# A change to a kernel

A Trainium2 kernel in Tile. Each change is traced through the code before it is run; then its result is given, and at the end why.

## The kernel

This version passes the check below.

~~~python
from contextlib import ExitStack
import numpy as np
import concourse.bass as bass
import concourse.tile as tile
from concourse import mybir
from concourse.masks import make_identity
from concourse._compat import with_exitstack
F32 = mybir.dt.float32
BF16 = mybir.dt.bfloat16
I32 = mybir.dt.int32
AF = mybir.ActivationFunctionType
ALU = mybir.AluOpType
AX = mybir.AxisListType
PSUM = bass.MemoryType.PSUM
P = 128
IB = 512
TB = IB // P
WB = 2 * IB
OWN = 704
LN_EPS = 1e-5
ALPHA = 0.2
E_MAX = 60.0
GAP = 64.0
@with_exitstack
def adj_resnorm_d4(ctx: ExitStack, tc: tile.TileContext, x_in, xT_in, adj, adjT, w0g, w0gT, a0, w1a, b1a,
                   w1b, b1b, w2, w2T, att_src, att_dst, b2, w3s, w3n, out):
    nc = tc.nc
    N, F = x_in.shape
    NT = N // P
    NB = N // IB
    NW = N // WB
    HID = w1a.shape[2]
    HH = HID // P
    H = att_src.shape[1]
    FO = F // H
    const = ctx.enter_context(tc.tile_pool(name="const", bufs=1))
    state = ctx.enter_context(tc.tile_pool(name="state", bufs=1))
    small = ctx.enter_context(tc.tile_pool(name="small", bufs=3))
    def load_const(src, shape, name):
        t = const.tile(shape, F32, name=name)
        nc.scalar.dma_start(t, src)
        return t
    x = state.tile([P, NT, F], F32, name="x")
    xT = state.tile([P, N], F32, name="xT")
    W0T = load_const(w0gT, [P, F], "W0T")
    A0 = load_const(a0, [P, 2], "A0")
    W0 = load_const(w0g, [P, F], "W0")
    for g in range(NB):
        nc.scalar.dma_start(xT[:, g * IB:(g + 1) * IB], xT_in[:, g * IB:(g + 1) * IB])
    B1A = load_const(b1a, [P, HH], "B1A")
    B1B = load_const(b1b, [P, 1], "B1B")
    W2 = load_const(w2, [P, F], "W2")
    ATS = load_const(att_src.rearrange("o h f -> (h f) o"), [P, 1], "ATS")
    ATD = load_const(att_dst.rearrange("o h f -> (h f) o"), [P, 1], "ATD")
    B2R = load_const(b2.to_broadcast([P, F]), [P, F], "B2R")
    W2S = const.tile([P, F + H], F32, name="W2S")
    nc.scalar.dma_start(W2S[:, 0:F], w2T)
    W3 = const.tile([P, 2, F], F32, name="W3")
    nc.scalar.dma_start(W3[:, 0, :], w3n)
    nc.scalar.dma_start(W3[:, 1, :], w3s)
    nc.scalar.dma_start(x, x_in.rearrange("(t p) f -> p t f", p=P))
    ident = const.tile([P, P], F32, name="ident")
    make_identity(nc, ident)
    nc.gpsimd.tensor_tensor(W3[:, 1, :], W3[:, 1, :], ident, ALU.add)
    ones = const.tile([P, 1], F32, name="ones")
    nc.vector.memset(ones, 1.0)
    rdeg = const.tile([P, NT], F32, name="rdeg")
    mv = const.tile([P, NT, 2], F32, name="mv")
    es = const.tile([P, NT, H], F32, name="es")
    cs = const.tile([P, NT, H], F32, name="cs")
    flag = const.tile([1, 1], I32, name="flag")
    def chunk(pool, src, ib, c):
        t = pool.tile([P, TB, IB], F32, name="chunk")
        nc.sync.dma_start(
            t, src[c * IB:(c + 1) * IB, ib * IB:(ib + 1) * IB].rearrange("(k p) i -> p k i", p=P))
        return t
    def transpose4(pool, name, src):
        p = pool.tile([P, TB, P], F32, name=name)
        for k in range(TB):
            nc.tensor.transpose(p[:, k, :], src(k), ident)
        return p
    def stats(r, t):
        st = small.tile([P, 6], F32, name="st")
        nc.vector.bn_stats(st, r)
        nc.vector.bn_aggr(mv[:, t, :], st)
    def normalize(r, g, on_act=False):
        tb = slice(g * TB, (g + 1) * TB)
        s = small.tile([P, TB], F32, name="rstd")
        nc.vector.tensor_scalar_add(s, mv[:, tb, 1], LN_EPS)
        nc.scalar.activation(s, s, AF.Sqrt)
        nc.vector.reciprocal(s, s)
        if on_act:
            m = small.tile([P, TB], F32, name="mean")
            nc.vector.scalar_tensor_tensor(m, mv[:, tb, 0], -1.0, s, op0=ALU.mult, op1=ALU.mult)
        for k in range(TB):
            if on_act:
                nc.scalar.activation(r[:, k, :], r[:, k, :], AF.Identity, bias=m[:, k:k + 1], scale=s[:, k:k + 1])
            else:
                nc.vector.tensor_scalar(r[:, k, :], r[:, k, :], mv[:, g * TB + k, 0:1], s[:, k:k + 1],
                                        op0=ALU.subtract, op1=ALU.mult)
    def normalize_x(g, pool, name):
        normalize(x[:, g * TB:(g + 1) * TB, :], g)
        p = transpose4(pool, name, lambda k: x[:, g * TB + k, :])
        nc.scalar.copy(xT[:, g * IB:(g + 1) * IB], p.rearrange("p k i -> p (k i)"))
    def layer0_general(ps_acc, ps_tr, ps_mm):
        nc.scalar.dma_start(xT, xT_in)
        nc.scalar.dma_start(x, x_in.rearrange("(t p) f -> p t f", p=P))
        with tc.tile_pool(name="g0", bufs=1) as l0:
            hw = state.tile([P, NT, F], F32, name="hw", tag="v")
            ep = l0.tile([P, N], F32, name="ep")
            em = l0.tile([P, N], F32, name="em")
            with tc.tile_pool(name="g0a", bufs=2) as l0a, tc.tile_pool(name="g0ld", bufs=4) as ld:
                u = l0a.tile([P, NT, 2], F32, name="u", bufs=1)
                for g in range(NB):
                    blk = slice(g * IB, (g + 1) * IB)
                    pT = ps_acc.tile([P, IB], F32, name="pacc")
                    nc.tensor.matmul(pT, W0, xT[:, blk], start=True, stop=True)
                    hwT = l0a.tile([P, IB], F32, name="hwT")
                    nc.scalar.copy(hwT, pT)
                    pn = ps_mm.tile([P, TB, F], F32, name="pmm")
                    for k in range(TB):
                        nc.tensor.matmul(pn[:, k, :], xT[:, g * IB + k * P:g * IB + (k + 1) * P], W0,
                                         start=True, stop=True)
                    nc.vector.tensor_copy(hw[:, g * TB:(g + 1) * TB, :], pn)
                    pu = ps_tr.tile([P, TB, 2], F32, name="ptr")
                    for k in range(TB):
                        nc.tensor.matmul(pu[:, k, :], hwT[:, k * P:(k + 1) * P], A0, start=True, stop=True)
                    nc.vector.tensor_copy(u[:, g * TB:(g + 1) * TB, :], pu)
                up = l0a.tile([P, NT, 2, 3], BF16, name="up", bufs=1)
                un = l0a.tile([P, NT, 2, 3], BF16, name="un", bufs=1)
                for part in range(3):
                    nc.vector.tensor_copy(up[:, :, :, part], u)
                    if part < 2:
                        nc.vector.tensor_sub(u, u, up[:, :, :, part])
                for s in range(2):
                    nc.vector.tensor_copy(un[:, :, s, :], up[:, :, 1 - s, :])
                sel = l0a.tile([6, 2, P], F32, name="sel", bufs=1)
                nc.vector.memset(sel, 0.0)
                nc.vector.memset(sel[0:3, 0, :], 1.0)
                nc.vector.tensor_scalar(sel[:, 1, :], sel[:, 0, :], -1.0, 1.0, op0=ALU.mult, op1=ALU.add)
                for ib in range(NB):
                    pe = ps_acc.tile([6, IB], F32, name="pacc")
                    for c in range(NB):
                        a = chunk(ld, adjT, ib, c)
                        pos = l0a.tile([P, TB, IB], BF16, name="pos")
                        neg = l0a.tile([P, TB, IB], BF16, name="neg")
                        nc.vector.tensor_scalar(pos, a, 0.0, None, op0=ALU.is_gt)
                        nc.vector.tensor_scalar(neg, a, 0.0, None, op0=ALU.is_lt)
                        for k in range(TB):
                            jt = c * TB + k
                            nc.tensor.matmul(pe, up[:, jt].rearrange("p s t -> p (s t)"), pos[:, k, :],
                                             start=jt == 0, stop=False)
                            nc.tensor.matmul(pe, un[:, jt].rearrange("p s t -> p (s t)"), neg[:, k, :],
                                             start=False, stop=jt == NT - 1)
                    parts = l0a.tile([6, IB], F32, name="parts")
                    nc.scalar.copy(parts, pe)
                    for s, e in ((0, ep), (1, em)):
                        pb = ps_mm.tile([P, IB], F32, name="pmm")
                        nc.tensor.matmul(pb, sel[:, s, :], parts, start=True, stop=True)
                        blk = e[:, ib * IB:(ib + 1) * IB]
                        nc.scalar.copy(blk, pb)
                        nc.vector.scalar_tensor_tensor(blk, blk, ALPHA, blk, op0=ALU.mult, op1=ALU.max)
                lo = l0a.tile([P, 2], F32, name="lo", bufs=1)
                nc.vector.tensor_reduce(lo[:, 0:1], ep, AX.X, ALU.min)
                nc.vector.tensor_reduce(lo[:, 1:2], em, AX.X, ALU.min)
                nc.vector.tensor_tensor(lo[:, 0:1], lo[:, 0:1], lo[:, 1:2], ALU.min)
                for e in (ep, em):
                    nc.vector.tensor_scalar(e, e, lo[:, 0:1], GAP, op0=ALU.subtract, op1=ALU.add)
            with tc.tile_pool(name="g0r", bufs=2) as l0r:
                for t in range(NT):
                    a = l0r.tile([P, N], F32, name="arow")
                    nc.sync.dma_start(a, adj[t * P:(t + 1) * P, :])
                    s = l0r.tile([P, N], F32, name="s")
                    m = small.tile([P, 1], F32, name="m")
                    mq = small.tile([P, 4], F32, name="mq")
                    nc.vector.scalar_tensor_tensor(s, a, 0.0, ep, op0=ALU.is_gt, op1=ALU.mult)
                    for h in range(4):
                        q = slice(h * N // 4, (h + 1) * N // 4)
                        sn = l0r.tile([P, N // 4], F32, name="sn")
                        nc.vector.scalar_tensor_tensor(sn, a[:, q], 0.0, em[:, q], op0=ALU.is_lt, op1=ALU.mult)
                        nc.vector.tensor_tensor_reduce(s[:, q], s[:, q], sn, 1.0, 0.0, ALU.add, ALU.max,
                                                       accum_out=mq[:, h:h + 1])
                    nc.vector.tensor_reduce(m, mq, AX.X, ALU.max)
                    nc.vector.tensor_scalar_mul(m, m, -1.0)
                    z = small.tile([P, 1], F32, name="zr")
                    nc.scalar.activation(s, s, AF.Exp, bias=m, accum_out=z)
                    nc.vector.reciprocal(z, z)
                    nc.vector.tensor_mul(s, s, a)
                    gT = l0r.tile([P, NT, P], F32, name="gT", bufs=1)
                    po = ps_acc.tile([P, F], F32, name="pacc")
                    for g in range(NB):
                        p = transpose4(ps_tr, "ptr", lambda k: s[:, (g * TB + k) * P:(g * TB + k + 1) * P])
                        nc.scalar.copy(gT[:, g * TB:(g + 1) * TB, :], p)
                    for jt in range(NT):
                        nc.tensor.matmul(po, gT[:, jt, :], hw[:, jt, :], start=jt == 0, stop=jt == NT - 1)
                    nc.vector.scalar_tensor_tensor(x[:, t, :], po, z, x[:, t, :], op0=ALU.mult, op1=ALU.add)
                    stats(x[:, t, :], t)
            for g in range(NB):
                normalize_x(g, ps_tr, "ptr")
    def layer0(ld, ps_acc, ps_tr, ps_mm):
        with tc.tile_pool(name="l0", bufs=1) as l0, tc.tile_pool(name="l0w", bufs=2) as l0w, \
                tc.tile_pool(name="ps_den", bufs=2, space=PSUM) as ps_den:
            hw = state.tile([P, NT, F], F32, name="hw", tag="v")
            numT = state.tile([P, N], F32, name="numT", tag="yn")
            u = l0.tile([P, NT, 2], F32, name="u")
            both = l0.tile([P, NT, 32], BF16, name="both")
            xp = l0.tile([P, NT, 32], BF16, name="xp")
            e = l0.tile([P, NT], F32, name="e")
            xe = l0.tile([P, NT], F32, name="xe")
            den = l0.tile([P, NT], F32, name="den")
            bad = l0.tile([P, NB * NB + 2], F32, name="bad")
            sel = l0.tile([P, 2], F32, name="sel")
            nc.vector.memset(both, 0.0)
            nc.vector.memset(xp, 0.0)
            for col in range(2):
                nc.vector.tensor_reduce(sel[:, col:col + 1],
                                        ident.rearrange("p (q c) -> p q c", q=4)[:, :, 3 * col:3 * col + 3],
                                        AX.XY, ALU.add)
            def split3(dst, col, v):
                for part in range(3):
                    nc.vector.tensor_copy(dst[:, :, col + part], v)
                    if part < 2:
                        nc.vector.tensor_sub(v, v, dst[:, :, col + part])
            WA = l0.tile([P, F + 2], F32, name="WA")
            pw = ps_mm.tile([P, 2], F32, name="pmm")
            nc.tensor.matmul(pw, W0T, A0, start=True, stop=True)
            nc.vector.tensor_copy(WA[:, 0:F], W0)
            nc.vector.tensor_copy(WA[:, F:F + 2], pw)
            for g in range(NB):
                tb = slice(g * TB, (g + 1) * TB)
                for half in range(2):
                    two = slice(g * TB + 2 * half, g * TB + 2 * half + 2)
                    pn = ps_mm.tile([P, 2, F + 2], F32, name="pmm")
                    for k in range(2):
                        t = g * TB + 2 * half + k
                        nc.tensor.matmul(pn[:, k, :], xT[:, t * P:(t + 1) * P], WA, start=True, stop=True)
                    nc.vector.tensor_copy(u[:, two, :], pn[:, :, F:F + 2])
                    nc.scalar.copy(hw[:, two, :], pn[:, :, 0:F])
                split3(both[:, tb, :], 0, u[:, tb, 0])
            def masks(a):
                pos = l0w.tile([P, TB, IB], BF16, name="pos", bufs=4)
                nc.vector.tensor_scalar(pos, a, 0.0, None, op0=ALU.is_gt)
                return pos
            def edge_sums(pe, pos, j, wgt, first, last):
                for k in range(TB):
                    nc.tensor.matmul(pe[32 * k:32 * k + 32, :], wgt[:, j * TB + k, :], pos[:, k, :],
                                     start=first, stop=last)
            def columns(pe):
                parts = l0w.tile([P, IB], F32, name="parts")
                nc.scalar.copy(parts, pe)
                pc = ps_tr.tile([P, TB, 2], F32, name="ptr")
                for k in range(TB):
                    nc.tensor.matmul(pc[:, k, :], parts[:, k * P:(k + 1) * P], sel, start=True, stop=True)
                return pc
            def product(p, j, a, first, last):
                for k in range(TB):
                    nc.tensor.matmul(p, hw[:, j * TB + k, :], a[:, k, :], start=first and k == 0,
                                     stop=last and k == TB - 1)
            def diagonal(i, p, pe, a, pos):
                product(p, i, a, i == 0, True)
                edge_sums(pe, pos, i, xp, True, True)
                nc.scalar.copy(numT[:, i * IB:(i + 1) * IB], p)
                tb = slice(i * TB, (i + 1) * TB)
                nc.vector.tensor_add(den[:, tb], columns(pe)[:, :, 1], den[:, tb])
            rest = None
            for i in range(NB):
                tb = slice(i * TB, (i + 1) * TB)
                p = ps_acc.tile([P, IB], F32, name="pacc")
                pe = ps_den.tile([P, IB], F32, name="pden")
                order = list(range(i + 1, NB)) + list(range(i)) + [i]
                for n, j in enumerate(order):
                    a = chunk(ld, adjT, i, j)
                    pos = masks(a)
                    edge_sums(pe, pos, j, both, n == 0, n == NB - 1)
                    junk = l0w.tile([P, TB, IB], BF16, name="junk", bufs=1)
                    nc.scalar.activation(junk, a, AF.Relu, scale=-1.0, accum_out=bad[:, i * NB + n:i * NB + n + 1])
                    if n == 1 and rest:
                        diagonal(*rest)
                    if j < i:
                        product(p, j, a, j == 0, False)
                sums = columns(pe)
                nc.vector.tensor_copy(e[:, tb], sums[:, :, 0])
                nc.vector.tensor_copy(den[:, tb], sums[:, :, 1])
                nc.vector.scalar_tensor_tensor(e[:, tb], e[:, tb], ALPHA, e[:, tb], op0=ALU.mult, op1=ALU.max)
                nc.vector.tensor_scalar(xe[:, tb], e[:, tb], -E_MAX, E_MAX, op0=ALU.max, op1=ALU.min)
                nc.scalar.activation(xe[:, tb], xe[:, tb], AF.Exp)
                nc.vector.tensor_mul(hw[:, tb, :], hw[:, tb, :], xe[:, tb][:, :, None].to_broadcast([P, TB, F]))
                split3(xp[:, tb, :], 3, xe[:, tb])
                nc.vector.tensor_copy(both[:, tb, 3:6], xp[:, tb, 3:6])
                rest = (i, p, pe, a, pos)
            last = NB * NB
            nc.vector.tensor_reduce(bad[:, last:last + 1], e, AX.X, ALU.max)
            nc.vector.tensor_scalar(bad[:, last:last + 1], bad[:, last:last + 1], E_MAX, None, op0=ALU.is_gt)
            nc.vector.tensor_reduce(bad[:, last + 1:last + 2], e, AX.X, ALU.min)
            nc.vector.tensor_scalar(bad[:, last + 1:last + 2], bad[:, last + 1:last + 2], -E_MAX, None, op0=ALU.is_lt)
            def finish(i):
                tb = slice(i * TB, (i + 1) * TB)
                z = small.tile([P, TB], F32, name="z")
                nc.vector.tensor_scalar_max(z, den[:, tb], 1e-27)
                nc.vector.reciprocal(z, z)
                nc.vector.scalar_tensor_tensor(z, den[:, tb], 0.0, z, op0=ALU.is_gt, op1=ALU.mult)
                q = transpose4(ps_tr, "ptr", lambda k: numT[:, (i * TB + k) * P:(i * TB + k + 1) * P])
                for k in range(TB):
                    t = i * TB + k
                    nc.vector.scalar_tensor_tensor(x[:, t, :], q[:, k, :], z[:, k:k + 1], x[:, t, :],
                                                   op0=ALU.mult, op1=ALU.add)
                    stats(x[:, t, :], t)
                normalize_x(i, ps_tr, "ptr")
            finished = []
            todo = [NB - 1]
            for i in range(NB - 1):
                tb = slice(i * TB, (i + 1) * TB)
                p = ps_acc.tile([P, IB], F32, name="pacc")
                pe = ps_den.tile([P, IB], F32, name="pden")
                for j in range(i + 1, NB):
                    a = chunk(ld, adjT, i, j)
                    edge_sums(pe, masks(a), j, xp, j == i + 1, j == NB - 1)
                    product(p, j, a, j == i + 1, j == NB - 1)
                    if rest:
                        diagonal(*rest)
                        rest = None
                    elif todo:
                        finished.append(todo.pop())
                        finish(finished[-1])
                blk = numT[:, i * IB:(i + 1) * IB]
                nc.vector.tensor_add(blk, p, blk)
                nc.vector.tensor_add(den[:, tb], columns(pe)[:, :, 1], den[:, tb])
                todo.append(i)
            for i in todo:
                finish(i)
                finished.append(i)
            total = small.tile([P, 2], F32, name="total")
            nc.vector.tensor_reduce(total[:, 0:1], bad, AX.X, ALU.add)
            nc.vector.tensor_scalar(total[:, 1:2], total[:, 0:1], 0.0, None, op0=ALU.not_equal)
            pb = ps_mm.tile([1, 2], F32, name="pmm")
            nc.tensor.matmul(pb, ones, total, start=True, stop=True)
            nc.vector.tensor_copy(flag, pb[:, 1:2])
        return finished
    def network(usual):
        with ExitStack() as whole:
            enter = lambda **kw: whole.enter_context(tc.tile_pool(reuse_waits="tile", **kw))
            l1_pools = ExitStack()
            with ExitStack() as first, ExitStack() as l1h_pool:
                ps_acc, ps_tr, ps_mm = [first.enter_context(tc.tile_pool(name=n, bufs=2, space=PSUM, reuse_waits="tile"))
                                        for n in ("ps_acc", "ps_tr", "ps_mm")]
                if not usual:
                    layer0_general(ps_acc, ps_tr, ps_mm)
                    finished = list(range(NB))
                ld = enter(name="ld", bufs=6)
                if usual:
                    finished = layer0(ld, ps_acc, ps_tr, ps_mm)
                dv = state.tile([96, N], BF16, name="dv")
                selD = state.tile([96, H, P], BF16, name="selD")
                l1 = l1_pools.enter_context(tc.tile_pool(name="l1", bufs=1, reuse_waits="tile"))
                l1w = l1_pools.enter_context(tc.tile_pool(name="l1w", bufs=2, reuse_waits="tile"))
                l1h = l1h_pool.enter_context(tc.tile_pool(name="l1h", bufs=1, reuse_waits="tile"))
                W1A = l1h.tile([P, 3, HID], F32, name="W1A")
                nc.scalar.dma_start(W1A, w1a.rearrange("k p f -> p k f"))
                W1B = l1h.tile([P, 3 * HH, F], F32, name="W1B")
                nc.scalar.dma_start(W1B, w1b.rearrange("k (h p) f -> p (k h) f", p=P))
                def elu(dst, p, bias):
                    r = l1w.tile([P, IB], F32, name="elu_r")
                    n = l1w.tile([P, IB], F32, name="elu_n")
                    nc.scalar.activation(r, p, AF.Relu, bias=bias)
                    nc.vector.tensor_scalar(n, p, bias, 0.0, op0=ALU.add, op1=ALU.min)
                    nc.scalar.activation(n, n, AF.Exp)
                    nc.vector.scalar_tensor_tensor(dst, n, -1.0, r, op0=ALU.add, op1=ALU.add)
                def propagate(stationary, order=range(NB), look=None):
                    for ib in range(NB):
                        p = ps_acc.tile([P, IB], F32, name="pacc")
                        for n, c in enumerate(order):
                            a = chunk(ld, adjT, ib, c)
                            if look:
                                look(a, n == 0)
                            for k in range(TB):
                                nc.tensor.matmul(p, stationary(c * TB + k), a[:, k, :], start=n == 0 and k == 0,
                                                 stop=n == NB - 1 and k == TB - 1)
                        yield ib, slice(ib * IB, (ib + 1) * IB), p
                t1 = state.tile([P, NT, F], F32, name="t1", tag="yn")
                t1T = l1.tile([P, N], F32, name="t1T", tag="t1T")
                hT = l1h.tile([P, HH, N], F32, name="hT")
                wd = l1h.tile([P, HH, F], F32, name="wd")
                nc.vector.tensor_sub(wd, W1B[:, 0:HH, :], W1B[:, 2 * HH:3 * HH, :])
                w2x = l1h.tile([P, HH, F], F32, name="w2x")
                nc.vector.tensor_scalar_mul(w2x, W1B[:, 2 * HH:3 * HH, :], 2.0)
                dsum = l1h.tile([P, IB], F32, name="dsum")
                def degree(a, first_one):
                    s = l1h.tile([P, 2, IB], F32, name="dhalf")
                    nc.vector.tensor_add(s, a[:, 0:2, :], a[:, 2:4, :])
                    if first_one:
                        nc.vector.tensor_add(dsum, s[:, 0, :], s[:, 1, :])
                    else:
                        nc.vector.tensor_add(dsum, dsum, s[:, 0, :])
                        nc.vector.tensor_add(dsum, dsum, s[:, 1, :])
                for ib, blk, p in propagate(lambda jt: x[:, jt, :], finished, degree):
                    nc.scalar.copy(t1T[:, blk], p)
                    pd = ps_mm.tile([P, TB], F32, name="pmm")
                    for k in range(TB):
                        nc.tensor.matmul(pd[:, k:k + 1], dsum[:, k * P:(k + 1) * P], ones, start=True, stop=True)
                    nc.vector.tensor_scalar_max(rdeg[:, ib * TB:(ib + 1) * TB], pd, 1.0)
                    q = transpose4(ps_tr, "ptr", lambda k: t1T[:, (ib * TB + k) * P:(ib * TB + k + 1) * P])
                    nc.vector.tensor_copy(t1[:, ib * TB:(ib + 1) * TB, :], q)
                nc.vector.reciprocal(rdeg, rdeg)
                v = state.tile([P, NT, F], F32, name="v")
                for ib, blk, p in propagate(lambda jt: t1[:, jt, :]):
                    t2T = l1w.tile([P, IB], F32, name="t2T")
                    nc.vector.scalar_tensor_tensor(t2T, p, 2.0, xT[:, blk], op0=ALU.mult, op1=ALU.subtract)
                    for hh in range(HH):
                        ph = ps_mm.tile([P, IB], F32, name="pmm")
                        for k, r in enumerate((xT[:, blk], t1T[:, blk], t2T)):
                            nc.tensor.matmul(ph, W1A[:, k, hh * P:(hh + 1) * P], r, start=k == 0, stop=k == 2)
                        elu(hT[:, hh, blk], ph, B1A[:, hh:hh + 1])
                    q = ps_tr.tile([P, TB, F], F32, name="ptr")
                    for k in range(TB):
                        for hh in range(HH):
                            nc.tensor.matmul(q[:, k, :], hT[:, hh, (ib * TB + k) * P:(ib * TB + k + 1) * P],
                                             w2x[:, hh, :], start=hh == 0, stop=hh == HH - 1)
                    nc.vector.tensor_copy(v[:, ib * TB:(ib + 1) * TB, :], q)
                w = state.tile([P, NT, F], F32, name="w", tag="yn")
                h0T = l1.tile([P, N], F32, name="h0T", tag="t1T")
                for ib, blk, p in propagate(lambda jt: v[:, jt, :]):
                    lvT = l1w.tile([P, IB], F32, name="t2T")
                    nc.scalar.copy(lvT, p)
                    q = ps_tr.tile([P, TB, F], F32, name="ptr")
                    for k in range(TB):
                        nc.tensor.matmul(q[:, k, :], lvT[:, k * P:(k + 1) * P], ident, start=True, stop=False)
                        for hh in range(HH):
                            nc.tensor.matmul(q[:, k, :], hT[:, hh, (ib * TB + k) * P:(ib * TB + k + 1) * P],
                                             W1B[:, HH + hh, :], start=False, stop=hh == HH - 1)
                    nc.vector.tensor_copy(w[:, ib * TB:(ib + 1) * TB, :], q)
                    ph = ps_mm.tile([P, IB], F32, name="pmm")
                    for hh in range(HH):
                        nc.tensor.matmul(ph, wd[:, hh, :], hT[:, hh, blk], start=hh == 0, stop=hh == HH - 1)
                    nc.scalar.copy(h0T[:, blk], ph)
            ps_d = enter(name="ps_d", bufs=1, space=PSUM)
            ps_nd = enter(name="ps_nd", bufs=1, space=PSUM)
            ps_p = enter(name="ps_p", bufs=1, space=PSUM)
            ps_x = enter(name="ps_x", bufs=1, space=PSUM)
            hc = state.tile([P, NT, H, FO], F32, name="hc", tag="v")
            y = xT.rearrange("p (t f) -> p t f", f=F)
            att = l1.tile([P, 2, H], F32, name="att")
            nc.vector.memset(att, 0.0)
            for h in range(H):
                hp = slice(h * FO, (h + 1) * FO)
                nc.vector.tensor_copy(att[hp, 0, h:h + 1], ATS[hp, :])
                nc.vector.tensor_copy(att[hp, 1, h:h + 1], ATD[hp, :])
            WD = l1.tile([P, 96], F32, name="WD")
            nc.vector.memset(WD, 0.0)
            pw = ps_x.tile([P, 2, H], F32, name="px")
            nc.tensor.matmul(pw, W2, att.rearrange("p s h -> p (s h)"), start=True, stop=True)
            nc.vector.tensor_copy(W2S[:, F:F + H], pw[:, 0, :])
            for part in range(3):
                nc.vector.tensor_copy(WD[:, 32 * part:32 * part + H], pw[:, 1, :])
            rows = small.tile([96, H], F32, name="rows")
            nc.vector.tensor_reduce(rows, ident[0:96, :].rearrange("p (q c) -> p c q", q=4)[:, 0:H, 0:3], AX.X, ALU.add)
            nc.vector.tensor_copy(selD, rows[:, :, None].to_broadcast([96, H, P]))
            def sources_and_targets(ib):
                blk = slice(ib * IB, (ib + 1) * IB)
                for half in range(2):
                    two = slice(ib * TB + 2 * half, ib * TB + 2 * half + 2)
                    pn = ps_x.tile([P, 2, F + H], F32, name="px")
                    for k in range(2):
                        t = ib * TB + 2 * half + k
                        nc.tensor.matmul(pn[:, k, :], xT[:, t * P:(t + 1) * P], W2S, start=True, stop=True)
                    nc.scalar.activation(cs[:, two, :], pn[:, :, F:F + H], AF.Exp, scale=0.2)
                    nc.scalar.activation(es[:, two, :], pn[:, :, F:F + H], AF.Exp, scale=0.8)
                    for k in range(2):
                        t = ib * TB + 2 * half + k
                        nc.vector.tensor_mul(hc[:, t], pn[:, k, 0:F].rearrange("p (h f) -> p h f", f=FO),
                                             cs[:, t, :][:, :, None].to_broadcast([P, H, FO]))
                pd = ps_x.tile([96, IB], F32, name="px")
                nc.tensor.matmul(pd, WD, xT[:, blk], start=True, stop=True)
                d = l1w.tile([96, IB], F32, name="elu_r")
                nc.scalar.activation(d, pd, AF.Exp, scale=-0.8)
                nc.vector.tensor_copy(dv[:, blk], d)
                nc.vector.tensor_sub(d, d, dv[:, blk])
                nc.vector.tensor_copy(dv[32:64, blk], d[32:64, :])
                nc.vector.tensor_copy(dv[64:96, blk], d[64:96, :])
                nc.vector.tensor_sub(d[64:96, :], d[64:96, :], dv[64:96, blk])
                nc.vector.tensor_copy(dv[64:96, blk], d[64:96, :])
                tb = slice(ib * TB, (ib + 1) * TB)
                nc.gpsimd.tensor_tensor(x[:, tb, :], x[:, tb, :], B2R[:, None, :].to_broadcast([P, TB, F]), ALU.add)
            def weights(nt, head, den):
                return cs[:, nt, head:head + 1].to_broadcast([P, FO]) if den else hc[:, nt, head, :]
            def attention(l2w, bufs, mp, hp):
                D = []
                for h in range(2):
                    d = ps_d.tile([P, 2, IB], F32, name=f"d{h}")
                    for mb in range(2):
                        nc.tensor.matmul(d[:, mb, :], selD[:, 2 * hp + h, :],
                                         dv[:, mp * WB + mb * IB:mp * WB + (mb + 1) * IB], start=True, stop=True)
                    D.append(d.rearrange("p b i -> p (b i)"))
                num = ps_nd.tile([P, IB], F32, name="num")
                den = ps_nd.tile([P, IB], F32, name="den")
                def product(acc, nt, r, is_den):
                    for h in range(2):
                        for mb in range(2):
                            q = 32 * (2 * h + mb)
                            nc.tensor.matmul(acc[q:q + 32, :], weights(nt, 2 * hp + h, is_den),
                                             r[:, h, mb * IB:(mb + 1) * IB], start=nt == 0, stop=nt == NT - 1)
                late = []
                for nt in range(NT):
                    if nt % 2 == 0:
                        a2t = ld.tile([P, 2, WB], F32, name="chunk")
                        nc.sync.dma_start(a2t, adj[nt * P:(nt + 2) * P, mp * WB:(mp + 1) * WB]
                                          .rearrange("(k p) i -> p k i", p=P))
                    a = a2t[:, nt % 2, :]
                    sq = l2w.tile([P, OWN], F32, name="sq", bufs=2)
                    nc.scalar.activation(sq, a[:, 0:OWN], AF.Square)
                    tau = l2w.tile([P, 2, WB], F32, name="tau", bufs=bufs)
                    tau2 = l2w.tile([P, 2, WB], F32, name="tau2", bufs=bufs)
                    E = lambda h: es[:, nt, 2 * hp + h:2 * hp + h + 1]
                    for h in range(2):
                        nc.vector.scalar_tensor_tensor(tau[:, h, :], D[h], E(h), a, op0=ALU.max, op1=ALU.mult)
                    nc.vector.scalar_tensor_tensor(tau2[:, 0, 0:OWN], D[0][:, 0:OWN], E(0), sq,
                                                   op0=ALU.max, op1=ALU.mult)
                    nc.gpsimd.tensor_tensor(tau2[:, 0, OWN:WB], tau[:, 0, OWN:WB], a[:, OWN:WB], ALU.mult)
                    nc.gpsimd.tensor_tensor(tau2[:, 1, :], tau[:, 1, :], a, ALU.mult)
                    product(den, nt, tau, True)
                    late.append((nt, tau2))
                    if len(late) > 1:
                        product(num, *late.pop(0), False)
                    yield
                product(num, *late.pop(0), False)
                nd = l2w.tile([P, 2, IB], F32, name="nd")
                nc.scalar.copy(nd[:, 1, :], den)
                nc.scalar.copy(nd[:, 0, :], num)
                q = transpose4(ps_x, "px", lambda k: nd[:, 1, k * P:(k + 1) * P])
                rd = small.tile([P, TB, 4], F32, name="rd")
                nc.vector.reciprocal(rd, q.rearrange("p k (g f) -> p k g f", f=FO)[:, :, :, 0])
                q = transpose4(ps_x, "px", lambda k: nd[:, 0, k * P:(k + 1) * P])
                z = l2w.tile([P, TB, 2, 2, FO], F32, name="z")
                nc.vector.tensor_mul(z.rearrange("p k h b f -> p (k h b) f"), q.rearrange("p k (g f) -> p (k g) f", f=FO),
                                     rd.rearrange("p k g -> p (k g)")[:, :, None].to_broadcast([P, TB * 4, FO]))
                for mb in range(2):
                    xb = x[:, (2 * mp + mb) * TB:(2 * mp + mb + 1) * TB, 2 * hp * FO:(2 * hp + 2) * FO]
                    xb = xb.rearrange("p k (h f) -> p k h f", f=FO)
                    eng = nc.vector if mp == NW - 1 and hp == 1 else nc.gpsimd
                    eng.tensor_tensor(xb, z[:, :, :, mb, :], xb, ALU.add)
            def layer3_block(j):
                tb = slice(j * TB, (j + 1) * TB)
                for t in range(j * TB, (j + 1) * TB):
                    stats(x[:, t, :], t)
                normalize(x[:, tb, :], j, on_act=True)
                q = transpose4(ps_x, "px", lambda k: x[:, j * TB + k, :])
                xb = l2w.tile([P, TB, P], F32, name="xb")
                nc.scalar.copy(xb, q)
                for half in range(2):
                    two = slice(j * TB + 2 * half, j * TB + 2 * half + 2)
                    q = ps_x.tile([P, 2, 2, F], F32, name="px")
                    for k in range(2):
                        nc.tensor.matmul(q[:, k].rearrange("p s f -> p (s f)"), xb[:, 2 * half + k, :],
                                         W3.rearrange("p s f -> p (s f)"), start=True, stop=True)
                    nc.scalar.copy(y[:, two, :], q[:, :, 0, :])
                    nc.scalar.copy(x[:, two, :], q[:, :, 1, :])
            def layer3_product(mp):
                for ib in range(NB):
                    blk = slice(ib * IB, (ib + 1) * IB)
                    last = mp == NW - 1
                    p = (ps_nd.tile([P, IB], F32, name="num") if last and ib % 2 else ps_p.tile([P, IB], F32, name="pp"))
                    for c in range(2):
                        a = chunk(ld, adjT, ib, 2 * mp + c)
                        for k in range(TB):
                            nc.tensor.matmul(p, y[:, (2 * mp + c) * TB + k, :], a[:, k, :],
                                             start=c == 0 and k == 0, stop=c == 1 and k == TB - 1)
                            if k < TB - 1:
                                yield
                        if c == 0:
                            yield
                    if mp == 0:
                        nc.scalar.copy(acc3[:, blk], p)
                    else:
                        nc.vector.tensor_add(acc3[:, blk], p, acc3[:, blk])
                    if last:
                        layer3_out(ib)
                    yield
            def layer3_out(ib):
                q = transpose4(ps_x, "px", lambda k: acc3[:, (ib * TB + k) * P:(ib * TB + k + 1) * P])
                o = l2w.tile([P, TB, F], F32, name="o", bufs=2)
                for k in range(TB):
                    t = ib * TB + k
                    nc.vector.scalar_tensor_tensor(o[:, k, :], q[:, k, :], rdeg[:, t:t + 1], x[:, t, :],
                                                   op0=ALU.mult, op1=ALU.add)
                    stats(o[:, k, :], t)
                normalize(o, ib)
                nc.scalar.dma_start(out[ib * IB:(ib + 1) * IB, :].rearrange("(k p) f -> p k f", p=P), o)
            with tc.tile_pool(name="l2a", bufs=1, reuse_waits="tile") as l2a:
                first_pass = attention(l2a, 2, 0, 0)
                ready = done = 0
                for ib in range(NB):
                    blk = slice(ib * IB, (ib + 1) * IB)
                    tb = slice(ib * TB, (ib + 1) * TB)
                    p = ps_p.tile([P, IB], F32, name="pp")
                    for c in range(NB):
                        a = chunk(ld, adjT, ib, c)
                        for k in range(TB):
                            nc.tensor.matmul(p, w[:, c * TB + k, :], a[:, k, :], start=c == 0 and k == 0,
                                             stop=c == NB - 1 and k == TB - 1)
                        if ib >= 2 and done < ready and (c % 2 or ready - done > TB):
                            next(first_pass)
                            done += 1
                    oT = l1w.tile([P, IB], F32, name="t2T")
                    nc.vector.tensor_add(oT, p, h0T[:, blk])
                    elu(oT, oT, B1B)
                    q = transpose4(ps_x, "px", lambda k: oT[:, k * P:(k + 1) * P])
                    nc.vector.tensor_add(x[:, tb, :], q, x[:, tb, :])
                    for t in range(ib * TB, (ib + 1) * TB):
                        stats(x[:, t, :], t)
                    normalize_x(ib, ps_x, "px")
                    sources_and_targets(ib)
                    ready += TB
                for _ in first_pass:
                    pass
            l1_pools.close()
            l2w = enter(name="l2w", bufs=1)
            acc3 = state.tile([P, N], F32, name="acc3", tag="yn")
            pieces = iter(())
            for mp in range(NW):
                for hp in range(H // 2):
                    if (mp, hp) != (0, 0):
                        for _ in attention(l2w, 3, mp, hp):
                            next(pieces, None)
                for _ in pieces:
                    pass
                for j in (2 * mp, 2 * mp + 1):
                    layer3_block(j)
                pieces = layer3_product(mp)
            for _ in pieces:
                pass
    network(True)
    with tc.If(nc.values_load(flag[0:1, 0:1], min_val=0, max_val=P) != 0):
        network(False)
def kernel(x, adj, L0_gnn_W, L0_gnn_a, L1_gnn_W0, L1_gnn_b0, L1_gnn_W1, L1_gnn_b1, L2_gnn_weight,
           L2_gnn_att_src, L2_gnn_att_dst, L2_gnn_bias, L3_gnn_W_self, L3_gnn_W_neigh):
    import concourse.bacc as bacc
    from concourse.bass_utils import run_bass_kernel_spmd
    x, adj = np.asarray(x), np.asarray(adj)
    column_blocks = lambda v: np.asarray(v).reshape(-1, P).T
    host = {
        "x": x, "xT": x.T, "adj": adj, "adjT": adj.T,
        "w0g": L0_gnn_W, "w0gT": np.asarray(L0_gnn_W).T, "a0": column_blocks(L0_gnn_a),
        "w1a": L1_gnn_W0, "b1a": column_blocks(L1_gnn_b0), "w1b": L1_gnn_W1, "b1b": column_blocks(L1_gnn_b1),
        "w2": L2_gnn_weight, "w2T": np.asarray(L2_gnn_weight).T, "att_src": L2_gnn_att_src,
        "att_dst": L2_gnn_att_dst, "b2": np.asarray(L2_gnn_bias)[None, :], "w3s": L3_gnn_W_self, "w3n": L3_gnn_W_neigh,
    }
    nc = bacc.Bacc("TRN2", target_bir_lowering=False, num_devices=1)
    arrays, args = {}, []
    for name, value in host.items():
        v = np.ascontiguousarray(value)
        arrays[f"in_{name}"] = v
        args.append(nc.dram_tensor(f"in_{name}", v.shape, mybir.dt.from_np(v.dtype), kind="ExternalInput").ap())
    args.append(nc.dram_tensor("out_0", x.shape, mybir.dt.from_np(x.dtype), kind="ExternalOutput").ap())
    with tile.TileContext(nc) as tc:
        adj_resnorm_d4(tc, *args)
    r = run_bass_kernel_spmd(nc, [arrays], core_ids=[0])
    return r.results[0]["out_0"]
~~~

## The check

Each version is built for the chip and then run in the instruction-level simulator with its race detector on. The run must end, and the outputs must be finite and agree with the reference within bounds. A version can fail by a data race, a semaphore race, a deadlock, NaN or inf, wrong values, a read of memory that it has not written, or a refusal by the build. The simulator fills memory that was never written with NaN and refuses most reads of bytes that still belong to an earlier tile. Tile gives a tile its slot at its first write; tiles of one tag take their slots in the order in which the code first writes them, while other ready work may be reordered; a deadlock over slots is found when the kernel is built.

## Change 1, to the kernel above

~~~diff
--- before.py
+++ after.py
@@ -58,7 +58,6 @@
     W3 = const.tile([P, 2, F], F32, name="W3")
     nc.scalar.dma_start(W3[:, 0, :], w3n)
     nc.scalar.dma_start(W3[:, 1, :], w3s)
-    nc.scalar.dma_start(x, x_in.rearrange("(t p) f -> p t f", p=P))
     ident = const.tile([P, P], F32, name="ident")
     make_identity(nc, ident)
     nc.gpsimd.tensor_tensor(W3[:, 1, :], W3[:, 1, :], ident, ALU.add)
@@ -69,10 +68,9 @@
     es = const.tile([P, NT, H], F32, name="es")
     cs = const.tile([P, NT, H], F32, name="cs")
     flag = const.tile([1, 1], I32, name="flag")
-    def chunk(pool, src, ib, c):
-        t = pool.tile([P, TB, IB], F32, name="chunk")
-        nc.sync.dma_start(
-            t, src[c * IB:(c + 1) * IB, ib * IB:(ib + 1) * IB].rearrange("(k p) i -> p k i", p=P))
+    def chunk(pool, src, ib, c, name="chunk"):
+        t = pool.tile([P, TB, IB], F32, name=name)
+        nc.sync.dma_start(t, src[ib, c])
         return t
     def transpose4(pool, name, src):
         p = pool.tile([P, TB, P], F32, name=name)
@@ -169,7 +167,7 @@
             with tc.tile_pool(name="g0r", bufs=2) as l0r:
                 for t in range(NT):
                     a = l0r.tile([P, N], F32, name="arow")
-                    nc.sync.dma_start(a, adj[t * P:(t + 1) * P, :])
+                    nc.sync.dma_start(a.rearrange("p (w i) -> p w i", w=NW), adj[:, t // 2, :, t % 2, :].rearrange("w p i -> p w i"))
                     s = l0r.tile([P, N], F32, name="s")
                     m = small.tile([P, 1], F32, name="m")
                     mq = small.tile([P, 4], F32, name="mq")
@@ -199,6 +197,7 @@
                 normalize_x(g, ps_tr, "ptr")
     def layer0(ld, ps_acc, ps_tr, ps_mm):
         with tc.tile_pool(name="l0", bufs=1) as l0, tc.tile_pool(name="l0w", bufs=2) as l0w, \
+                tc.tile_pool(name="l0k", bufs=3) as l0k, \
                 tc.tile_pool(name="ps_den", bufs=2, space=PSUM) as ps_den:
             hw = state.tile([P, NT, F], F32, name="hw", tag="v")
             numT = state.tile([P, N], F32, name="numT", tag="yn")
@@ -262,22 +261,49 @@
                 nc.scalar.copy(numT[:, i * IB:(i + 1) * IB], p)
                 tb = slice(i * TB, (i + 1) * TB)
                 nc.vector.tensor_add(den[:, tb], columns(pe)[:, :, 1], den[:, tb])
+            def above(i, kept):
+                p = ps_acc.tile([P, IB], F32, name="pacc")
+                pe = ps_mm.tile([P, IB], F32, name="pmm")
+                for n, (j, a) in enumerate(kept):
+                    edge_sums(pe, masks(a), j, xp, n == 0, n == len(kept) - 1)
+                    product(p, j, a, n == 0, n == len(kept) - 1)
+                blk = numT[:, i * IB:(i + 1) * IB]
+                nc.vector.tensor_add(blk, p, blk)
+                tb = slice(i * TB, (i + 1) * TB)
+                nc.vector.tensor_add(den[:, tb], columns(pe)[:, :, 1], den[:, tb])
             rest = None
+            kept = {}
             for i in range(NB):
                 tb = slice(i * TB, (i + 1) * TB)
-                p = ps_acc.tile([P, IB], F32, name="pacc")
+                p = None
                 pe = ps_den.tile([P, IB], F32, name="pden")
-                order = list(range(i + 1, NB)) + list(range(i)) + [i]
+                order = [*range(i + 3, NB), *range(i)]
+                order = order[:2] + list(range(i + 1, min(i + 3, NB))) + order[2:] + [i]
+                kept[i], known = [], []
                 for n, j in enumerate(order):
-                    a = chunk(ld, adjT, i, j)
+                    if i < j <= i + 2:
+                        a = chunk(l0k, adjT, i, j, f"keep{j - i}")
+                        kept[i].append((j, a))
+                    else:
+                        a = chunk(ld, adjT, i, j)
+                    own = a
                     pos = masks(a)
                     edge_sums(pe, pos, j, both, n == 0, n == NB - 1)
                     junk = l0w.tile([P, TB, IB], BF16, name="junk", bufs=1)
                     nc.scalar.activation(junk, a, AF.Relu, scale=-1.0, accum_out=bad[:, i * NB + n:i * NB + n + 1])
                     if n == 1 and rest:
                         diagonal(*rest)
+                        if i >= 3:
+                            above(i - 3, kept.pop(i - 3))
+                    if j <= i and p is None and n > 0:
+                        p = ps_acc.tile([P, IB], F32, name="pacc")
                     if j < i:
+                        known.append((j, a))
+                    while n > 0 and known:
+                        j, a = known.pop(0)
                         product(p, j, a, j == 0, False)
+                if i == 4:
+                    tc.keep_in_program_order(nc.sync.dma_start(x, x_in.rearrange("(t p) f -> p t f", p=P)))
                 sums = columns(pe)
                 nc.vector.tensor_copy(e[:, tb], sums[:, :, 0])
                 nc.vector.tensor_copy(den[:, tb], sums[:, :, 1])
@@ -287,7 +313,7 @@
                 nc.vector.tensor_mul(hw[:, tb, :], hw[:, tb, :], xe[:, tb][:, :, None].to_broadcast([P, TB, F]))
                 split3(xp[:, tb, :], 3, xe[:, tb])
                 nc.vector.tensor_copy(both[:, tb, 3:6], xp[:, tb, 3:6])
-                rest = (i, p, pe, a, pos)
+                rest = (i, p, pe, own, pos)
             last = NB * NB
             nc.vector.tensor_reduce(bad[:, last:last + 1], e, AX.X, ALU.max)
             nc.vector.tensor_scalar(bad[:, last:last + 1], bad[:, last:last + 1], E_MAX, None, op0=ALU.is_gt)
@@ -307,25 +333,32 @@
                     stats(x[:, t, :], t)
                 normalize_x(i, ps_tr, "ptr")
             finished = []
-            todo = [NB - 1]
-            for i in range(NB - 1):
+            todo = []
+            late = [lambda: diagonal(*rest), lambda: above(NB - 3, kept[NB - 3]), lambda: above(NB - 2, kept[NB - 2])]
+            late_done = [[NB - 1], [NB - 3], [NB - 2]]
+            for i in range(NB - 3):
                 tb = slice(i * TB, (i + 1) * TB)
-                p = ps_acc.tile([P, IB], F32, name="pacc")
-                pe = ps_den.tile([P, IB], F32, name="pden")
-                for j in range(i + 1, NB):
+                p = None
+                for j in range(i + 3, NB):
                     a = chunk(ld, adjT, i, j)
-                    edge_sums(pe, masks(a), j, xp, j == i + 1, j == NB - 1)
-                    product(p, j, a, j == i + 1, j == NB - 1)
-                    if rest:
-                        diagonal(*rest)
-                        rest = None
+                    if p is None:
+                        p = ps_acc.tile([P, IB], F32, name="pacc")
+                        pe = ps_den.tile([P, IB], F32, name="pden")
+                    edge_sums(pe, masks(a), j, xp, j == i + 3, j == NB - 1)
+                    product(p, j, a, j == i + 3, j == NB - 1)
+                    if i == 0 and j == i + 3:
+                        late.pop(0)()
+                        todo += late_done.pop(0)
                     elif todo:
-                        finished.append(todo.pop())
+                        finished.append(todo.pop(0))
                         finish(finished[-1])
                 blk = numT[:, i * IB:(i + 1) * IB]
                 nc.vector.tensor_add(blk, p, blk)
                 nc.vector.tensor_add(den[:, tb], columns(pe)[:, :, 1], den[:, tb])
                 todo.append(i)
+                if late:
+                    late.pop(0)()
+                    todo += late_done.pop(0)
             for i in todo:
                 finish(i)
                 finished.append(i)
@@ -502,8 +535,7 @@
                 for nt in range(NT):
                     if nt % 2 == 0:
                         a2t = ld.tile([P, 2, WB], F32, name="chunk")
-                        nc.sync.dma_start(a2t, adj[nt * P:(nt + 2) * P, mp * WB:(mp + 1) * WB]
-                                          .rearrange("(k p) i -> p k i", p=P))
+                        nc.sync.dma_start(a2t, adj[mp, nt // 2])
                     a = a2t[:, nt % 2, :]
                     sq = l2w.tile([P, OWN], F32, name="sq", bufs=2)
                     nc.scalar.activation(sq, a[:, 0:OWN], AF.Square)
@@ -635,9 +667,11 @@
     import concourse.bacc as bacc
     from concourse.bass_utils import run_bass_kernel_spmd
     x, adj = np.asarray(x), np.asarray(adj)
+    def blocks(v, rows, cols):
+        return v.reshape(v.shape[0] // rows, rows // P, P, v.shape[1] // cols, cols).transpose(3, 0, 2, 1, 4)
     column_blocks = lambda v: np.asarray(v).reshape(-1, P).T
     host = {
-        "x": x, "xT": x.T, "adj": adj, "adjT": adj.T,
+        "x": x, "xT": x.T, "adj": blocks(adj, 2 * P, 2 * IB), "adjT": blocks(adj.T, IB, IB),
         "w0g": L0_gnn_W, "w0gT": np.asarray(L0_gnn_W).T, "a0": column_blocks(L0_gnn_a),
         "w1a": L1_gnn_W0, "b1a": column_blocks(L1_gnn_b0), "w1b": L1_gnn_W1, "b1b": column_blocks(L1_gnn_b1),
         "w2": L2_gnn_weight, "w2T": np.asarray(L2_gnn_weight).T, "att_src": L2_gnn_att_src,
~~~

### Trace

1. The hunks in order:
- Prologue: the ScalarE-queue load of `x` goes.
- `chunk`: source is now `src[ib, c]`, and the tag is a parameter.
- `layer0_general`: `arow` is loaded from a 5-D `adj`.
- `layer0` header: new pool `l0k`, `bufs=3`, tags `keep1` and `keep2`.
- First pass: new `above` (a `pacc` and a `pmm` bank), new visiting order, kept chunks, late allocation of `p`, `x` loaded at `i == 4`.
- `rest`: carries `own` instead of `a`.
- Second pass: rows 0..NB-4, columns from `i + 3`, with `late` and `late_done`.
- Attention: `adj[mp, nt // 2]`.
- Host: `blocks` re-lays both matrices.

2. Size. N is not printed. `weights` broadcasts to FO and `product` writes 32 rows, so FO = 32, and `[P, F]` with P-row weights gives F = 128, H = 4. The `x` load needs NB above 4, and four N-wide state tags (N·4 bytes each) rule out NB = 16 beside the other pools. NB = 8 (N = 4096, NT = 32, NW = 4) is taken; NB = 6 obeys the same formulas.

3. Host layout. `blocks(v, rows, cols)` reshapes to (R, rows/P, P, C, cols), and `transpose(3, 0, 2, 1, 4)` gives (C, R, P, rows/P, cols). For `adjT` this is [8, 8, 128, 4, 512]; `src[ib, c]` is column block ib, row block c, with row c·512 + k·128 + p. That is the old `(k p) i -> p k i`. For `adj` it is [4, 16, 128, 2, 1024]; `adj[mp, nt // 2]` has rows (nt + k)·128 + p. In the general path `adj[:, t // 2, :, t % 2, :]` is [w, p, i], turned to p w i, and the destination splits N into 4 × 1024. All three match. N and F still come from `x_in.shape`.

4. Space in `layer0`, bytes per partition:
- state: 4 × 16384 + dv 8192 + selD 1024 = 74752.
- const about 5760, small about 1056 (32-byte padding).
- ld 6 × 8192 = 49152.
- l0: 256 + 2 × 2048 + 3 × 128 + 288 + 32 + 544 = 5600.
- l0w: pos 16384 + parts 4096 + junk 4096 = 24576.
- l0k: 2 × 3 × 8192 = 49152.

The sum is 210048. The Trainium skill, on the SBUF page, leaves about 208 KiB = 212992 after the descriptor scratch. The margin is about 2,800 bytes: tight, but it fits. `l0k` closes before the `l1` pools open.

5. PSUM. ps_acc, ps_tr, ps_mm and ps_den take two banks each, 8 in all, unchanged. `above` puts a [128, 512] fp32 tile, exactly one bank, in `pmm`.

6. Visiting order:
- i = 0: [3,4,1,2,5,6,7,0]
- i = 1: [4,5,2,3,6,7,0,1]
- i = 4: [7,0,5,6,1,2,3,4]
- i = 5: [0,1,6,7,2,3,4,5]
- i = 6: [0,1,7,2,3,4,5,6]
- i = 7: [0,...,7]

Each has eight distinct entries ending in i, so `n == 0` and `n == NB - 1` still open and close the `pe` group, and all 64 `bad` columns are written.

7. Can the inner `j, a = known.pop(0)` corrupt `rest`? At i = 5, n = 0 defers j = 0; at n = 1 the loop pops 0 then 1. By n = 7 `known` is empty, j == i appends nothing, and `own = a` was set right after the load. `pos` and `edge_sums` use the loop's `j` before the pops. `rest` holds chunk (i, i).

8. Does the accumulation in `p` start once? Columns below i appear ascending, so `j == 0` comes first with `start`. At i = 0 `p` is allocated at n = 7 and never multiplied; `diagonal` starts it through `i == 0`. On each `p` one start opens the bank, so no second clear of written-bits hits an open group. `edge_sums` in `above` starts once in each of four quadrants, which the Trainium skill's PSUM page treats as independent zero regions.

9. Coverage and timing of `above`. For row r it runs in trip r + 3 for r = 0..4 and needs xp and scaled hw of r + 1, r + 2. Trip r + 2 ended by writing `split3(xp...)` and scaling hw, so both exist. `diagonal(r)` ran in trip r + 1, so its overwriting copy into `numT` precedes `tensor_add(blk, p, blk)`. Rows 5 and 6 come through `late`: diagonals 5 and 6 ran in trips 6 and 7. Columns r + 3 and up come in the second pass; columns below r came in the first pass through `product` and `both`. Are kept columns counted twice in den? `both[..., 3:6]` is still zero for j > i when that block is summed, so no.

10. Second pass:
- i = 0: j = 3 runs diagonal(7), todo = [7]; j = 4 finishes 7; the end adds 0, then above(5) adds 5.
- i = 1: finishes 0 and 5; the end adds 1, then above(6) adds 6.
- i = 2: finishes 1 and 6; adds 2.
- i = 3: finishes 2. i = 4: finishes 3. The tail finishes 4.

`finished` = [7,0,5,1,6,2,3,4], all eight once. No row finishes before its last addition. `kept` has lost keys 0..4, so `kept[5]` and `kept[6]` are present; `kept[6]` has one pair, and `len(kept)` inside `above` is that list's length.

11. Slot cycles.
- `keep1`, `keep2`: trip i first writes at n = 2 at the earliest. Tiles i - 3 get their last read in `above(i - 3)` at n = 1, before it in code, and that call needs only earlier chunks. Three slots suffice.
- `ld`: own(i - 1), a deferred chunk and the current one, three of six.
- `pos`: rest, n = 0, n = 1, then two from `above`; the fifth write needs a free slot, and rest's reader `diagonal` precedes it.
- `pacc`: p(i - 1), above's p, p(i); above's p needs at most the other slot, and p(i) waits on `diagonal`, already in code. In the second pass p(7) and the new p share two.
- `pden`: pe(i - 1) and pe(i).
- `pmm`: drained by `columns` at once.

No wait points forward in the code.

12. `x`. Who writes it before its first read? The first reader is `finish(7)`, after trip 4's `nc.sync.dma_start(x, ...)`; layer 0 reads `xT`, not `x`, until then. Tile tracks the write, so `stats` and the add wait on its completion. The general path reloads `x` itself. The `normalize_x` writes of `xT` come after all hw matmuls. The body of `tc.keep_in_program_order` is not printed; its argument is the DMA instruction.

13. Engines: the new additions take one PSUM operand and one SBUF operand on VectorE, and no GpSimd instruction touches PSUM. Per-partition runs in the new loads are contiguous 8 KiB, far below descriptor limits.

14. Forecast: the layout, coverage, finish order and slots all close. The riskiest new accesses are the kept chunks held across three trips, closed by `above(i - 3, kept.pop(i - 3))` standing ahead of the third slot's reuse. What remains open is the space margin of about 2,800 bytes and the unseen builder call. A pass is expected.

Verdict before the run: it passes the check (chance of passing: 85 in 100).

### Result

The version passed the check.

## Why change 1 passed

A near version deadlocked:

~~~text
DeadlockException: Deadlock detected!
Tile keep1_623 (needed by I-624, InstDMACopy from kernel.py::73) is waiting for a slot of tag 'keep1' (without tag= or offset=, a tile's tag is its name) of pool 'l0k' (bufs=3); all of that tag's slots are held by keep1_274, keep1_375, keep1_497.
Tile keep2_633 (needed by I-634, InstDMACopy from kernel.py::73) is waiting for a slot of tag 'keep2' (without tag= or offset=, a tile's tag is its name) of pool 'l0k' (bufs=3); all of that tag's slots are held by keep2_284, keep2_385, keep2_507.
[cut]
~~~

From that version to this one:

~~~diff
--- before.py
+++ after.py
@@ -278,5 +278,6 @@
                 p = None
                 pe = ps_den.tile([P, IB], F32, name="pden")
-                order = list(range(i + 1, NB)) + list(range(i)) + [i]
+                order = [*range(i + 3, NB), *range(i)]
+                order = order[:2] + list(range(i + 1, min(i + 3, NB))) + order[2:] + [i]
                 kept[i], known = [], []
                 for n, j in enumerate(order):
~~~

The likeliest place to break was the reuse of the `keep1` and `keep2` slots, three per tag. Row i's tiles take the slots of row i - 3, whose last reader is `above(i - 3, kept.pop(i - 3))`, placed at `n == 1`. The line `order = order[:2] + list(range(i + 1, min(i + 3, NB))) + order[2:] + [i]` puts two other blocks first, so row i's kept tiles are first written at n = 2 and n = 3, after that reader.

In the near version the order began with i + 1 and i + 2. At trip 3 `keep1` was wanted at n = 0 and `keep2` at n = 1, whose `chunk` call also precedes `above(0, ...)`. The message names the three holders per tag (likely rows 0, 1 and 2) and the waiting DMAs I-624 and I-634.

The message is cut before it shows the rest of the cycle. Likely the new chunk's `masks(a)` must take its `pos` slot before those of `above`, since tiles of one tag are first written in code order. `above` then cannot run first and free the slot.

The deciding rule, slots by first write in code order within a tag, comes from the check's statement; the printed part of the message shows only the waiting tiles and the holders of their slots. The near version gave no program, so nothing reached a chip.

The trace in hindsight. Step 11 decided it: first write at n = 2, release at n = 1.

Step 13 is false in "Per-partition runs in the new loads are contiguous 8 KiB": chunk and attention loads are 8192 bytes, but `arow` loads come in 1024 × 4 = 4096-byte runs, and the moved `x` load in 512-byte runs for F = 128. Step 14's "third slot's reuse" is loose: reuse begins at row 3, which takes row 0's slot, the first of the three.

The 210048-byte sum recounts, with NB = 8 inferred in step 2 from unprinted shapes. The pass settles that the space fits and that the builder accepts `tc.keep_in_program_order`, whose body step 12 noted as unseen. It does not show whether the general path ran.

To carry over. When a change keeps tiles across loop trips, find the trip where the tag's slots run out and check that the oldest tile's last reader stands in the code before the new tile's first write, and so before any tile computed from the new tile whose tag that reader also needs.
